# A change to a kernel

A Trainium2 kernel in raw Bass. Each change is traced through the code before it is run; then its result is given, and at the end why.

## The inputs

The reference program's inputs, by name, type and shape:

~~~text
x: float32 [128, 64, 128]
ctx_1024: float32 [128, 64, 128]
mask_BxSxS2_bf0: bool [128, 64, 64]
L0_attn_Wq: float32 [128, 128]
L0_attn_bq: float32 [128]
L0_attn_Wk: float32 [128, 128]
L0_attn_bk: float32 [128]
L0_attn_Wv: float32 [128, 128]
L0_attn_bv: float32 [128]
L0_attn_Wo: float32 [128, 128]
L0_attn_bo: float32 [128]
L0_xattn_Wq: float32 [128, 128]
L0_xattn_Wk: float32 [128, 128]
L0_xattn_Wv: float32 [128, 128]
L0_xattn_Wo: float32 [128, 128]
L0_ffn_W1: float32 [8, 512, 128]
L0_ffn_W2: float32 [8, 128, 512]
L0_ffn_Wr: float32 [8, 128]
~~~

## The kernel

This version passes the check below. Parts that the changes do not touch are left out, as marked.

~~~python
import numpy as np
import concourse.bass as bass
from concourse import mybir
from contextlib import ExitStack
F32, F16, BF16, U8, U32 = (mybir.dt.float32, mybir.dt.float16, mybir.dt.bfloat16, mybir.dt.uint8, mybir.dt.uint32)
ACT = mybir.ActivationFunctionType
ALU = mybir.AluOpType
AX = mybir.AxisListType
B, S, D = 128, 64, 128
TOK = B * S
P = 128
NT = TOK // P
GT = 4
GTOK = GT * P
G = NT // GT
GB = GTOK // S
HB = GB // 2
E, DFF, FC = 8, 512, 4
EPS = 1e-5
WS = 64.0
IWS = 1.0 / WS
BIG = float(2.0 ** 100)
class Layer:
    def __init__(self, name, heads, cross, w):
# ... lines 25 to 34 stand in the diff
    if isinstance(value, int) and value <= 0:
        return
    eng.wait_ge(sem, value)
def wait_apart(eng, sem, value, reached, count):
    value = value if isinstance(value, int) else eng.to_reg(value)
    eng.wait_ge(reached, count)
    wait(eng, sem, value)
def units(layer):
    return [(u // 2, u % 2) for u in range(layer.nh)]
def program(nc, x, ctx_in, mask, wstack, biases, w1, w2, wr, const, out):
    ctx = ExitStack()
    with ctx:
        def sb(name, shape, dt):
            return ctx.enter_context(nc.sbuf_tensor(name, shape, dt))
        def sem(name):
# ... lines 50 to 56 stand in the diff
        Wrf = sb("Wrf", [P, E], F32)
        Wrh = sb("Wrh", [P, E], F16)
        Wrl = sb("Wrl", [P, E], F16)
# ... lines 60 to 68 stand in the diff
        W2l = sb("W2l", [P, E * DFF], F16)
        wst = sb("wst", [P, E * DFF], F32)
        xth = [sb(f"xth{i}", [P, GTOK], F16) for i in range(2)]
        xtl = [sb(f"xtl{i}", [P, GTOK], F16) for i in range(2)]
# ... lines 73 to 86 stand in the diff
                vz[la.name, part] = [sb(f"vz_{la.name}_{part}{i}", [P, 2, GT * la.quads, 2, 2, la.dk + 1], F16)
                                     for i in range(2)]
# ... lines 89 to 95 stand in the diff
        atl = sb("atl", [P, GTOK], F16)
        xs = [sb(f"xs{i}", [P, GT, D], F32) for i in range(2)]
        z = sb("z", [P, GT, D], F32)
        z2 = sb("z2", [P, GT, D], F32)
        st = sb("st", [P, GT, 6], F32)
        mv = sb("mv", [P, GT, 2], F32)
        ve = sb("ve", [P, GT], F32)
        mhalf = sb("mhalf", [P, GT], F32)
        rstd = sb("rstd", [P, GT], F32)
        XTh = sb("XTh", [P, TOK], F16)
        XTl = sb("XTl", [P, TOK], F16)
        lg, prob, hot0, hot1 = (wst[:, n * NT * E:(n + 1) * NT * E].rearrange("p (t e) -> p t e", e=E) for n in range(4))
# ... lines 108 to 113 stand in the diff
        bank = [ctx.enter_context(nc.psum_tensor(f"bank{i}", [P, 512], F32)) for i in range(8)]
        SC, TB, PVB, M0, M1 = bank[0:2], bank[2:4], bank[4:6], bank[6], bank[7]
        ld_x = [sem("ld_x0"), sem("ld_x1")]
        ld_w, ld_w1, ld_w2 = sem("ld_w"), sem("ld_w1"), sem("ld_w2")
        pool_ready, prep, wh_done, w1_split, w2_split = (sem(n) for n in "pool_ready prep wh_done w1_split w2_split".split())
        var_eps = sem("var_eps")
# ... lines 120 to 126 stand in the diff
        f_h, f_si, f_sl, f_y, f_ac, f_st, f_mv, f_rs, f_fin, stored = (sem(n) for n in (
            "f_h f_si f_sl f_y f_ac f_st f_mv f_rs f_fin stored").split())
        block = ctx.enter_context(nc.Block())
        x_v = x.rearrange("b s d -> (b s) d").rearrange("(g t p) d -> g p t d", t=GT, p=P)
        c_v = ctx_in.rearrange("b s d -> (b s) d").rearrange("(g t p) d -> g p t d", t=GT, p=P)
        o_v = out.rearrange("b s d -> (b s) d").rearrange("(g t p) d -> g p t d", t=GT, p=P)
        m_v = mask.rearrange("(g b) q k -> g q b k", b=GB)
# ... lines 134 to 139 left out
        def expert_loop(eng, expert):
            def rest(g):
                with eng.Fori(1, E // 2) as j:
# ... lines 143 to 150 left out
                rest(g)
        def vsrc(la, b2_, jp):
            return M0[S * b2_:S * b2_ + S, :].rearrange("p (n j c d) -> p n j c d", j=2, c=2, d=la.dk)[:, :, jp]
        def vdst(la, part, i, b2_, jp):
            return vz[la.name, part][i][S * jp:S * jp + S, b2_, :, jp, :, 0:la.dk]
# ... lines 156 to 162 stand in the diff
            sp.dma_start(bf[1:2, :], biases).then_inc(ld_w, 16)
            for g in range(2):
                sp.dma_start(X[:, g * GT:(g + 1) * GT, :], x_v[g]).then_inc(ld_x[g], 16)
            with sp.Fori(1, G // 2) as j:
                for i in range(2):
                    wait_apart(sp, ld_x[i], 16 * j, ld_x[i], 16)
                    sp.dma_start(X[:, bass.ds((2 * j + i) * GT, GT), :], x_v[bass.ds(2 * j + i, 1)].rearrange("o p t d -> p (o t) d")).then_inc(ld_x[i], 16)
# ... lines 170 to 176 stand in the diff
            with sp.Fori(1, G // 2) as j:
                for i in range(2):
# ... lines 179 to 185 stand in the diff
            sp.wait_ge(stored, 16 * G)
        @block.gpsimd
# ... lines 188 to 196 stand in the diff
                        for par in range(2):
                            nc.gpsimd.memset(v[S * jp:S * jp + S, par, :, jp, :, la.dk:la.dk + 1], WS).then_inc(pool_ready, 1)
            def stage(g, i, done, transposed):
                wait_apart(pool, transposed, g - 1, pool_ready, POOL_READY)
                nc.gpsimd.tensor_copy(xs[i][:], X[:, bass.ds(g * GT, GT), :]).then_inc(done, 1)
            def inv_std(g, stats_done, before, done):
                wait_apart(pool, stats_done, g + 1, pool_ready, POOL_READY)
                nc.gpsimd.tensor_scalar(ve[:], mv[:, :, 1], EPS, None, ALU.add).then_inc(var_eps, 1)
# ... lines 205 to 212 stand in the diff
                def ahead(g, i):
                    if not la.cross:
                        wait_apart(pool, ld_x[i], 8 * (g - i) + 16, pool_ready, POOL_READY)
                    stage(g, i, s["xs"], s["xt"])
                    if la.cross:
                        convert(g, i)
                def body(g, i, first, last):
                    if not last:
                        ahead(g + 1, 1 - i)
                    if not first:
                        inv_std(g - 1, s["mv"], before, s["rs"])
                ahead(0, 0)
                over_groups(pool, body)
                inv_std(G - 1, s["mv"], before, s["rs"])
            pool.wait_ge(pool_ready, POOL_READY)
            attention(SELF, 0)
            pool.wait_ge(sems["self"]["fin"], G)
            attention(CROSS, G)
            pool.wait_ge(sems["cross"]["fin"], G)
            for g in range(2):
                nc.gpsimd.tensor_copy(xs[g][:], X[:, g * GT:(g + 1) * GT, :]).then_inc(r_xs, 1)
            with pool.Fori(1, G // 2) as j:
                for i in range(2):
                    wait_apart(pool, r_xt, 2 * j + i - 1, pool_ready, POOL_READY)
                    nc.gpsimd.tensor_copy(xs[i][:], X[:, bass.ds((2 * j + i) * GT, GT), :]).then_inc(r_xs, 1)
# ... lines 238 to 240 left out
        def _(pe):
            def three(out_, l, r, start=True, stop=True, last_inc=None, **kw):
                (lh, ll), (rh, rl) = l, r
                nc.tensor.matmul(out_, lh, rh, start=start, stop=False, **kw)
                nc.tensor.matmul(out_, lh, rl, start=False, stop=False, **kw)
                return nc.tensor.matmul(out_, ll, rh, start=False, stop=stop, **kw)
# ... lines 247 to 253 stand in the diff
                    for t in range(GT):
                        m = nc.tensor.transpose(M0[:, t * P:(t + 1) * P], xs[i][:, t, :], ident[:])
                    m.then_inc(s["xt"], 1)
                def CT(g, i):
                    pe.wait_ge(ld_c[i], 8 * (g - i) + 16)
                    wait(pe, s["zz"], g - 2)
                    for t in range(GT):
                        m = nc.tensor.transpose(M1[:, t * P:(t + 1) * P], cin[i][:, t, :], ident[:])
                    m.then_inc(s["ct"], 1)
                def proj(out_, w, r, bias, done):
                    m = three(out_, (Wh[:, w, :], Wl[:, w, :]), r, stop=bias is None)
                    if bias is not None:
                        m = nc.tensor.matmul(out_, b2[:, bias * D:(bias + 1) * D], ones2[:], start=False, stop=True)
                    m.then_inc(done, 1)
                def Qp(g, i):
                    pe.wait_ge(s["xl"], g + 1)
                    proj(M0[:], la.wq, (xth[i][:], xtl[i][:]), None if la.cross else 0, s["q"])
                def Kp(g, i):
                    if la.cross:
                        pe.wait_ge(s["cl"], g + 1)
                        proj(M1[:], la.wk, (cth[i][:], ctl[i][:]), None, s["k"])
                    else:
                        wait(pe, s["zz"], g - 2)
# ... lines 277 to 282 stand in the diff
                        m = three(M0[:, c], (src[0][:, c], src[1][:, c]), (Wh[:, la.wv, :], Wl[:, la.wv, :]), stop=la.cross)
                        if not la.cross:
                            m = nc.tensor.matmul(M0[:, c], ones2[:, 0:P], b2[:, 2 * D:3 * D], start=False, stop=True)
                    m.then_inc(s["v"], 1)
# ... lines 287 to 311 stand in the diff
                    wait(pe, s["pl"], n - 1)
                    for b in range(HB):
                        m = nc.tensor.transpose(TB[u % 2][:, b * P:(b + 1) * P], pr[u % 2][:, b * P:(b + 1) * P], ident[:])
                    m.then_inc(s["t"], 1)
                def values(g, u, i):
                    n = g * la.nh + u
                    quad, half = us[u]
                    pe.wait_ge(s["pl"], n + 1)
                    wait(pe, s["nm"], n - 1)
                    if u == 0:
                        pe.wait_ge(s["vl"], g + 1)
                    for b in range(HB):
                        bb = half * HB + b
                        c = slice(b * P, (b + 1) * P)
                        v = [vz[la.name, part][i][:, bb % 2, (bb // 2) * la.quads + quad].rearrange("p j c d -> p (j c d)") for part in "hl"]
                        m = three(PVB[u % 2][:, b * W:(b + 1) * W], (pth[u % 2][:, c], ptl[u % 2][:, c]), v)
                    m.then_inc(s["pv"], 1)
                def AT(g, i):
                    pe.wait_ge(s["nm"], (g + 1) * la.nh)
                    pe.wait_ge(s["kl"], min(g + 3, G) if isinstance(g, int) else g + 3)
                    for t in range(GT):
                        m = nc.tensor.transpose(M1[:, t * P:(t + 1) * P], at[i][:, t, :], ident[:])
                    m.then_inc(s["at"], 1)
                def O(g, i):
                    pe.wait_ge(s["al"], g + 1)
                    for t in range(GT):
                        c = slice(t * P, (t + 1) * P)
                        m = three(M1[:, c], (ath[:, c], atl[:, c]), (Wh[:, la.wo, :], Wl[:, la.wo, :]), stop=la.cross)
                        if not la.cross:
                            m = nc.tensor.matmul(M1[:, c], ones2[:, 0:P], b2[:, 3 * D:4 * D], start=False, stop=True)
                    m.then_inc(s["o"], 1)
                def body(g, i, first, last):
                    for u in range(la.nh):
# ... lines 345 to 358 stand in the diff
                            if la.cross and u == slot(la, "CT"):
                                CT(g + 1, 1 - i)
                            if u == slot(la, "QK"):
                                Qp(g + 1, 1 - i)
                                Kp(g + 1, 1 - i)
# ... lines 364 to 366 left out
                            AT(g - 1, 1 - i)
                XT(0, 0)
                if la.cross:
                    CT(0, 0)
                Qp(0, 0)
# ... lines 372 to 377 stand in the diff
                O(G - 1, 1)
            pe.wait_ge(prep, PREP)
            attention(SELF)
            pe.wait_ge(sems["self"]["fin"], G)
            attention(CROSS)
            pe.wait_ge(sems["cross"]["fin"], G)
            pe.wait_ge(prep, PREP)
            def route(g, i):
                tb, lb = bank[i], bank[2 + i]
                pe.wait_ge(r_xs, g + 1)
                for t in range(GT):
                    m = nc.tensor.transpose(tb[:, t * P:(t + 1) * P], xs[i][:, t, :], ident[:])
                m.then_inc(r_xt, 1)
                pe.wait_ge(r_xl, g + 1)
                for t in range(GT):
                    rows = [q[:, bass.ds(g * GTOK + t * P, P)] for q in (XTh, XTl)]
# ... lines 394 to 400 left out
            def up(g, e, f):
                n = g * (E * FC) + e * FC + f
                wait(pe, f_si, n - 3)
                cols = bass.ds(e * DFF + f * P, P)
                rows = [q[:, bass.ds(g * GTOK, GTOK)] for q in (XTh, XTl)]
                three(H[f][:], (W1h[:, cols], W1l[:, cols]), rows).then_inc(f_h, 1)
            def down(g, e, f, par):
                n = g * (E * FC) + e * FC + f
                pe.wait_ge(f_sl, n + 1)
                if f == 0:
                    wait(pe, f_ac, g * E + e - 1)
# ... lines 412 to 433 left out
        def _(act):
            act.wait_ge(ld_w, 96)
            nc.scalar.activation(Wh[:], Wf[:], ACT.Copy, scale=WS).then_inc(wh_done, 1)
            def attention(la):
                s = sems[la.name]
                us = units(la)
                def xh(g, i):
                    act.wait_ge(s["xt"], g + 1)
                    nc.scalar.activation(xth[i][:], M0[:], ACT.Copy).then_inc(s["xh"], 1)
                def ch(g, i):
                    act.wait_ge(s["ct"], g + 1)
                    nc.scalar.activation(cth[i][:], M1[:], ACT.Copy).then_inc(s["ch"], 1)
                def qkh(g, i):
# ... lines 447 to 453 stand in the diff
                        for jp in range(2):
# ... lines 455 to 462 stand in the diff
                def ah(g):
                    act.wait_ge(s["at"], g + 1)
# ... lines 465 to 475 stand in the diff
                            if la.cross and u == slot(la, "CT"):
                                ch(g + 1, 1 - i)
                            if u == slot(la, "QK"):
                                qkh(g + 1, 1 - i)
                            if u == slot(la, "V"):
                                vh(g + 1, 1 - i)
                        if u == slot(la, "AT") and not first:
                            ah(g - 1)
                xh(0, 0)
                if la.cross:
                    ch(0, 0)
                qkh(0, 0)
                vh(0, 0)
                ex(0, 0)
# ... lines 490 to 495 stand in the diff
                act.wait_ge(r_xt, g + 1)
                nc.scalar.activation(XTh[:, bass.ds(g * GTOK, GTOK)], bank[i][:], ACT.Copy).then_inc(r_xh, 1)
            with act.Fori(0, G // 2) as j:
                route(2 * j, 0)
                route(2 * j + 1, 1)
            act.wait_ge(r_sub, 1)
            nc.scalar.activation(prob, lg, ACT.Exp).then_inc(r_ex, 1)
            def silu(g, e, f):
                n = g * (E * FC) + e * FC + f
                act.wait_ge(f_h, n + 1)
                wait(act, f_sl, n - 3)
                nc.scalar.activation(s32[f][:], bank[f][:], ACT.Silu, scale=IWS)
                nc.scalar.activation(sh[f][:], bank[f][:], ACT.Silu, scale=IWS).then_inc(f_si, 1)
            def expert(g, e, par, first, head):
# ... lines 510 to 513 left out
        def _(dve):
            links = [0]
            def link(ins):
                links[0] += 1
                ins.then_inc(prep, 1)
                dve.wait_ge(prep, links[0])
            dve.wait_ge(ld_w, 96)
            dve.wait_ge(pool_ready, POOL_READY)
            dve.wait_ge(wh_done, 1)
# ... lines 523 to 534 stand in the diff
                nc.vector.tensor_scalar(dst_h[:], wst[:], WS, None, ALU.mult).then_inc(done, 1)
                dve.wait_ge(done, 1)
                nc.vector.scalar_tensor_tensor(out=dst_l[:], in0=wst[:], scalar=WS, in1=dst_h[:], op0=ALU.mult, op1=ALU.subtract).then_inc(done, 1)
            def attention(la):
# ... lines 539 to 545 stand in the diff
                    dve.wait_ge(s["xh"], g + 1)
                    nc.vector.tensor_tensor(xtl[i][:], M0[:], xth[i][:], ALU.subtract).then_inc(s["xl"], 1)
                def cl(g, i):
                    dve.wait_ge(s["ch"], g + 1)
                    nc.vector.tensor_tensor(ctl[i][:], M1[:], cth[i][:], ALU.subtract).then_inc(s["cl"], 1)
# ... lines 551 to 578 stand in the diff
                def norm(g, u, i):
                    n = g * la.nh + u
                    quad, half = us[u]
                    dve.wait_ge(s["pv"], n + 1)
                    pv = PVB[u % 2][:, 0:HB * W].rearrange("p (b jc e) -> p b jc e", b=HB, jc=4)
                    nc.vector.reciprocal(rc[u % 2][:], pv[:, :, :, la.dk]).then_inc(s["rc"], 1)
                    dve.wait_ge(s["rc"], n + 1)
                    for c in range(2):
                        for b2_ in range(2):
                            rows = slice(S * c, S * c + S)
                            src = PVB[u % 2][rows, 0:HB * W].rearrange("p (t b j c e) -> p t b j c e", t=HB // 2, b=2, j=2, c=2)[:, :, b2_, :, c, 0:la.dk]
                            r = rc[u % 2][rows].rearrange("p (t b) (j c) -> p t b j c", b=2, c=2)[:, :, b2_, :, c].unsqueeze(3).to_broadcast([S, HB // 2, 2, la.dk])
                            dst = at[i][S * b2_:S * b2_ + S, half * 2:half * 2 + 2, :].rearrange(
                                "p t (c n j e) -> p t c n j e", c=2, n=la.quads, j=2)[:, :, c, quad]
                            m = nc.vector.tensor_tensor(dst, src, r, ALU.mult)
                    m.then_inc(s["nm"], 1)
                def al(g):
                    dve.wait_ge(s["ah"], g + 1)
                    nc.vector.tensor_tensor(atl[:], M1[:], ath[:], ALU.subtract).then_inc(s["al"], 1)
                def xg(g):
                    return X[:, bass.ds(g * GT, GT), :]
                def stats(g):
                    dve.wait_ge(s["o"], g + 1)
                    nc.vector.scalar_tensor_tensor(out=z[:], in0=M1[:].rearrange("p (t d) -> p t d", t=GT), scalar=IWS, in1=xg(g),
                                                   op0=ALU.mult, op1=ALU.add).then_inc(s["zz"], 1)
                    dve.wait_ge(s["zz"], g + 1)
                    layer_stats(s["st"], s["mv"], g)
                def finish(g):
# ... lines 607 to 623 stand in the diff
                            if la.cross and u == slot(la, "CT"):
                                cl(g + 1, 1 - i)
                            if u == slot(la, "QK"):
                                qkl(g + 1, 1 - i)
                            if u == slot(la, "V"):
                                vl(g + 1, 1 - i)
                        if u == slot(la, "AT") and not first:
                            al(g - 1)
                        if u == slot(la, "O") and not first:
                            finish(g - 1)
                xl(0, 0)
                if la.cross:
# ... lines 636 to 642 stand in the diff
                stats(G - 1)
                finish(G - 1)
            def layer_stats(st_sem, mv_sem, g):
                for t in range(GT):
                    m = nc.vector.bn_stats(st[:, t, :], z[:, t, :])
                m.then_inc(st_sem, 1)
                wait_apart(dve, st_sem, g + 1, prep, PREP)
                for t in range(GT):
                    m = nc.vector.bn_aggr(mv[:, t, :], st[:, t, :])
# ... lines 652 to 661 left out
            def route(g, i):
                dve.wait_ge(r_xh, g + 1)
                cols = bass.ds(g * GTOK, GTOK)
                nc.vector.tensor_tensor(XTl[:, cols], bank[i][:], XTh[:, cols], ALU.subtract).then_inc(r_xl, 1)
                dve.wait_ge(r_lg, g + 1)
                nc.vector.tensor_scalar(lg[:, bass.ds(g * GT, GT), :], bank[2 + i][:, 0:GT * E].rearrange("p (t e) -> p t e", t=GT),
                                        IWS, None, ALU.mult).then_inc(r_lc, 1)
# ... lines 669 to 672 left out
            def each(v):
                return v.unsqueeze(2).to_broadcast([P, NT, E])
            link(nc.vector.tensor_reduce(rt[:, 0], lg, AX.X, ALU.max))
            nc.vector.tensor_tensor(lg, lg, each(rt[:, 0]), ALU.subtract).then_inc(r_sub, 1)
            dve.wait_ge(r_ex, 1)
# ... lines 678 to 684 stand in the diff
                link(nc.vector.tensor_tensor(hot[k], prob, each(top), ALU.is_equal))
                link(nc.vector.tensor_tensor(hot[k], hot[k], rank, ALU.mult))
                link(nc.vector.tensor_reduce(first, hot[k], AX.X, ALU.min))
                link(nc.vector.tensor_tensor(hot[k], rank, each(first), ALU.is_equal))
                if k == 0:
                    link(nc.vector.scalar_tensor_tensor(out=prob, in0=hot[k], scalar=-2.0, in1=prob, op0=ALU.mult, op1=ALU.add))
            link(nc.vector.tensor_tensor(rt[:, 0], rt[:, 3], rt[:, 4], ALU.add))
            link(nc.vector.reciprocal(rt[:, 1], rt[:, 0]))
            for k in range(2):
                link(nc.vector.scalar_tensor_tensor(out=rt[:, 5 + k], in0=rt[:, 3 + k], scalar=IWS, in1=rt[:, 1], op0=ALU.mult, op1=ALU.mult))
                link(nc.vector.tensor_tensor(hot[k], hot[k], each(rt[:, 5 + k]), ALU.mult))
            link(nc.vector.tensor_tensor(gate[:].rearrange("p g e t -> p g t e"), hot[0].rearrange("p (g t) e -> p g t e", t=GT),
                                         hot[1].rearrange("p (g t) e -> p g t e", t=GT), ALU.add))
            def low(g, e, f):
                n = g * (E * FC) + e * FC + f
                dve.wait_ge(f_si, n + 1)
                nc.vector.tensor_tensor(sl[f][:], s32[f][:], sh[f][:], ALU.subtract).then_inc(f_sl, 1)
            def add(g, e, par, fresh):
# ... lines 703 to 712 left out
            def out_norm(g):
                dve.wait_ge(f_ac, (g + 1) * E)
# ... lines 715 to 717 left out
                wait_apart(dve, f_st, g + 1, prep, PREP)
# ... lines 719 to 721 left out
            def out_fin(g):
                wait(dve, stored, g * 16)
# ... lines 724 to 727 left out
            def expert(g, e, par, first, head):
                low(g, e, 0)
                low(g, e, 1)
                if head and not first:
                    add(g - 1, E - 1, 1 - par, False)
                    out_norm(g - 1)
                elif not head:
                    add(g, e - 1, 1 - par, isinstance(e, int) and e == 1)
                low(g, e, 2)
                if head and not first:
                    out_fin(g - 1)
                low(g, e, 3)
            expert_loop(dve, expert)
# ... lines 741 to 748 stand in the diff
    return SLOTS[la.name][what]
def kernel(x, ctx_1024, mask_BxSxS2_bf0, L0_attn_Wq, L0_attn_bq, L0_attn_Wk, L0_attn_bk, L0_attn_Wv, L0_attn_bv, L0_attn_Wo,
           L0_attn_bo, L0_xattn_Wq, L0_xattn_Wk, L0_xattn_Wv, L0_xattn_Wo, L0_ffn_W1, L0_ffn_W2, L0_ffn_Wr):
    import concourse.bacc as bacc
    from concourse.bass_utils import run_bass_kernel_spmd
    def by_head_pair(w, la):
        w = np.asarray(w).reshape(la.quads, 2, 2, la.dk, D)
        return w.transpose(2, 0, 1, 3, 4).reshape(D, D)
    wstack = np.stack([np.asarray(w) for w in (
# ... lines 758 to 769 stand in the diff
        "w1": np.asarray(L0_ffn_W1).reshape(E * DFF, D).T,
        "w2": np.asarray(L0_ffn_W2).reshape(E, D, FC, P).transpose(3, 0, 2, 1).reshape(P, E * FC * D),
        "wr": np.asarray(L0_ffn_Wr).T, "const": const,
    }
    nc = bacc.Bacc("TRN2", target_bir_lowering=False, num_devices=1)
    feeds, args = {}, []
    for name, a in arrays.items():
        feeds[f"{name}_dram"] = np.ascontiguousarray(a)
        args.append(nc.dram_tensor(f"{name}_dram", a.shape, mybir.dt.from_np(a.dtype), kind="ExternalInput").ap())
    args.append(nc.dram_tensor("out_dram", (B, S, D), F32, kind="ExternalOutput").ap())
    program(nc, *args)
    return run_bass_kernel_spmd(nc, [feeds], core_ids=[0]).results[0]["out_dram"]
~~~

## The check

Each version is built for the chip and then run in the instruction-level simulator with its race detector on. The run must end, and the outputs must be finite and agree with the reference within bounds. A version can fail by a data race, a semaphore race, a deadlock, NaN or inf, wrong values, a read of memory that it has not written, or a refusal by the build. The simulator fills memory that was never written with NaN and refuses most reads of bytes that still belong to an earlier tile.

## Change 1, to the kernel above

~~~diff
--- before.py
+++ after.py
@@ -25,10 +25,13 @@
         self.name, self.cross = name, cross
         self.dk = D // heads
         self.quads = heads // 4
-        self.rows = D // self.quads
         self.nh = self.quads * 2
         self.wq, self.wk, self.wv, self.wo = w
+        self.qclasses = 4 if cross else 2
+        self.masks = 8 if cross else 0
         self.qscale = IWS * float(np.float32(self.dk ** -0.5))
+    def classes(self, quad):
+        return 2 * (quad // 2), 2 * (quad % 2)
 SELF = Layer("self", 8, False, (0, 1, 2, 3))
 CROSS = Layer("cross", 16, True, (4, 5, 6, 7))
 def wait(eng, sem, value):
@@ -50,7 +53,8 @@
             return ctx.enter_context(nc.semaphore(name))
         X = sb("X", [P, NT, D], F32)
         ident = sb("ident", [P, P], F32)
-        cst = sb("cst", [P, 16], F32)
+        cst = sb("cst", [P, 24], F32)
+        msc = sb("msc", [P, 16], F32)
         Wf = sb("Wf", [P, 8, D], F32)
         Wh = sb("Wh", [P, 8, D], F16)
         Wl = sb("Wl", [P, 8, D], F16)
@@ -60,9 +64,10 @@
         bf = sb("bf", [2, 4 * D], F32)
         bh = sb("bh", [2, 4 * D], F16)
         bl = sb("bl", [2, 4 * D], F32)
-        b2 = sb("b2", [2, 4 * D], F16)
-        ones2 = sb("ones2", [2, GTOK], F16)
-        negI = sb("negI", [S, 2 * S], BF16)
+        b2 = sb("b2", [P, 4 * D], F16)
+        ones2 = sb("ones2", [P, GTOK], F16)
+        bigI = sb("bigI", [P, P], BF16)
+        negI = sb("negI", [P, P], BF16)
         W1h = sb("W1h", [P, E * DFF], F16)
         W1l = sb("W1l", [P, E * DFF], F16)
         W2h = sb("W2h", [P, E * DFF], F16)
@@ -73,14 +78,14 @@
         cin = [sb(f"cin{i}", [P, GT, D], F32) for i in range(2)]
         cth = [sb(f"cth{i}", [P, GTOK], F16) for i in range(2)]
         ctl = [sb(f"ctl{i}", [P, GTOK], F16) for i in range(2)]
-        mraw = [sb(f"mraw{i}", [S, GB, S], U8) for i in range(2)]
-        mbf = [sb(f"mbf{i}", [S, GB, S], BF16) for i in range(2)]
+        mraw = [sb(f"mraw{i}", [P, GB, S], U8) for i in range(2)]
+        mbf = [sb(f"mbf{i}", [P, GB, S], BF16) for i in range(2)]
         qh = sb("qh", [P, GTOK], F16)
         ql = sb("ql", [P, GTOK], F16)
         qzh = [sb(f"qzh{i}", [P, GB, 4, S], F16) for i in range(2)]
         qzl = [sb(f"qzl{i}", [P, GB, 4, S], F16) for i in range(2)]
-        kh = [sb(f"kh{i}", [P, GTOK], F16) for i in range(2)]
-        kl = [sb(f"kl{i}", [P, GTOK], F16) for i in range(2)]
+        kh = sb("kh", [P, GTOK], F16)
+        kl = sb("kl", [P, GTOK], F16)
         vz = {}
         for la in (SELF, CROSS):
             for part in "hl":
@@ -89,7 +94,7 @@
         pr = [sb(f"pr{i}", [P, 512], F32) for i in range(2)]
         pth = [sb(f"pth{i}", [P, 512], F16) for i in range(2)]
         ptl = [sb(f"ptl{i}", [P, 512], F16) for i in range(2)]
-        mx = [sb(f"mx{i}", [P, 8], F32) for i in range(2)]
+        mx = [sb(f"mx{i}", [P, 8], BF16) for i in range(2)]
         rc = [sb(f"rc{i}", [P, HB, 4], F32) for i in range(2)]
         at = [sb(f"at{i}", [P, GT, D], F32) for i in range(2)]
         ath = sb("ath", [P, GTOK], F16)
@@ -108,6 +113,8 @@
         hot = (hot0, hot1)
         rt = wst[:, 4 * NT * E:4 * NT * E + 7 * NT].rearrange("p (r t) -> p r t", t=NT)
         gate = sb("gate", [P, G, E, GT], F32)
+        kzh, kzl = ([XTh[:, n * 4 * GTOK:(n + 1) * 4 * GTOK].rearrange("p (b c s) -> p b c s", b=GB, c=4) for n in (m, m + 1)]
+                    for m in (0, 2))
         s32 = pr + [xs[i][:].rearrange("p t d -> p (t d)") for i in range(2)]
         sh = pth + xth
         sl = ptl + xtl
@@ -120,7 +127,7 @@
         ld_c = [sem("ld_c0"), sem("ld_c1")]
         ld_m = [sem("ld_m0"), sem("ld_m1")]
         mask_done = sem("mask_done")
-        NAMES = ("xs xt xh xl ct ch cl q qh ql qz k kh kl v vh vl s mx sub ex t ph pl pv rc nm at ah al o zz st mv rs fin").split()
+        NAMES = ("xs xt xh xl ct ch cl q qh ql k kh klo kl qz kz v vh vl s mx inj ex t ph pl pv rc nm at ah al o zz st mv rs fin").split()
         sems = {la.name: {n: sem(f"{la.name}_{n}") for n in NAMES} for la in (SELF, CROSS)}
         r_xt, r_xh, r_xl, r_lg, r_lc = sem("r_xt"), sem("r_xh"), sem("r_xl"), sem("r_lg"), sem("r_lc")
         r_xs, r_sub, r_ex = sem("r_xs"), sem("r_sub"), sem("r_ex")
@@ -156,7 +163,7 @@
         @block.sync
         def _(sp):
             sp.dma_start(ident[:], const[:, 0:P]).then_inc(ld_w, 16)
-            sp.dma_start(cst[:], const[:, P:P + 16]).then_inc(ld_w, 16)
+            sp.dma_start(cst[:], const[:, P:P + 24]).then_inc(ld_w, 16)
             sp.dma_start(Wf[:], wstack.rearrange("w p d -> p w d")).then_inc(ld_w, 16)
             sp.dma_start(Wrf[:], wr).then_inc(ld_w, 16)
             sp.dma_start(bf[0:1, :], biases).then_inc(ld_w, 16)
@@ -170,7 +177,8 @@
             sp.dma_start(wst[:], w1).then_inc(ld_w1, 16)
             for g in range(2):
                 sp.dma_start(cin[g][:], c_v[g]).then_inc(ld_c[g], 16)
-                sp.dma_start(mraw[g][:], m_v[g]).then_inc(ld_m[g], 16)
+                for c in range(2):
+                    sp.dma_start(mraw[g][S * c:S * c + S], m_v[g]).then_inc(ld_m[g], 16)
             sp.wait_ge(w1_split, 2)
             sp.dma_start(wst[:], w2).then_inc(ld_w2, 16)
             sc = sems["cross"]
@@ -179,7 +187,8 @@
                     wait_apart(sp, sc["ct"], 2 * j + i - 1, ld_x[i], 16)
                     sp.dma_start(cin[i][:], c_v[bass.ds(2 * j + i, 1)].rearrange("o p t d -> p (o t) d")).then_inc(ld_c[i], 16)
                     wait_apart(sp, mask_done, 2 * j + i - 1, ld_x[i], 16)
-                    sp.dma_start(mraw[i][:], m_v[bass.ds(2 * j + i, 1)].rearrange("o q b k -> q (o b) k")).then_inc(ld_m[i], 16)
+                    for c in range(2):
+                        sp.dma_start(mraw[i][S * c:S * c + S], m_v[bass.ds(2 * j + i, 1)].rearrange("o q b k -> q (o b) k")).then_inc(ld_m[i], 16)
             with sp.Fori(0, G) as g:
                 wait_apart(sp, f_fin, g + 1, ld_x[0], 16)
                 sp.dma_start(o_v[bass.ds(g, 1)].rearrange("o p t d -> p (o t) d"), z[:]).then_inc(stored, 16)
@@ -188,9 +197,10 @@
         def _(pool):
             nc.gpsimd.memset(ones2[:], 1.0).then_inc(pool_ready, 1)
             nc.gpsimd.memset(mhalf[:], -0.5).then_inc(pool_ready, 1)
+            nc.gpsimd.memset(b2[:], 0.0).then_inc(pool_ready, 1)
             zeroed = [nc.gpsimd.memset(v[:].rearrange("p a b c d e -> p (a b c d e)"), 0.0).then_inc(pool_ready, 1)
                       for pair in vz.values() for v in pair]
-            pool.wait_ge(pool_ready, 2 + len(zeroed))
+            pool.wait_ge(pool_ready, 3 + len(zeroed))
             for la in (SELF, CROSS):
                 for v in vz[la.name, "h"]:
                     for jp in range(2):
@@ -205,8 +215,9 @@
                 pool.wait_ge(var_eps, before + g + 1)
                 nc.gpsimd.tensor_tensor(rstd[:], ve[:], mhalf[:], ALU.pow).then_inc(done, 1)
             def convert(g, i):
-                wait_apart(pool, ld_m[i], 8 * (g - i) + 16, pool_ready, POOL_READY)
-                wait_apart(pool, sems["cross"]["s"], (g - 1) * CROSS.nh, pool_ready, POOL_READY)
+                wait_apart(pool, ld_m[i], 16 * (g - i) + 32, pool_ready, POOL_READY)
+                if not isinstance(g, int) or g >= 2:
+                    wait_apart(pool, sems["cross"]["s"], (g - 1) * CROSS.nh, pool_ready, POOL_READY)
                 nc.gpsimd.tensor_copy(mbf[i][:], mraw[i][:]).then_inc(mask_done, 1)
             def attention(la, before):
                 s = sems[la.name]
@@ -247,7 +258,7 @@
             def attention(la):
                 s = sems[la.name]
                 us = units(la)
-                R, W = la.rows, 4 * (la.dk + 1)
+                W = 4 * (la.dk + 1)
                 def XT(g, i):
                     pe.wait_ge(s["xs"], g + 1)
                     wait(pe, s["vl"], g)
@@ -277,6 +288,7 @@
                         proj(M1[:], la.wk, (xth[i][:], xtl[i][:]), 1, s["k"])
                 def Vp(g, i):
                     pe.wait_ge(s["ql"], g + 1)
+                    pe.wait_ge(s["qz"], g + 1)
                     src = (cth[i], ctl[i]) if la.cross else (xth[i], xtl[i])
                     for t in range(GT):
                         c = slice(t * P, (t + 1) * P)
@@ -287,25 +299,29 @@
                 def scores(g, u, i):
                     n = g * la.nh + u
                     quad, half = us[u]
-                    wait(pe, s["sub"], n - 1)
+                    qc, kc = la.classes(quad)
+                    wait(pe, s["ex"], n - 1)
                     if u == 0:
                         pe.wait_ge(s["kl"], g + 1)
-                    r = slice(quad * R, (quad + 1) * R)
+                        pe.wait_ge(s["kz"], g + 1)
                     bnk = SC[u % 2]
                     if la.cross:
                         if u == 0:
                             pe.wait_ge(mask_done, g + 1)
-                        nc.tensor.matmul(bnk[:].rearrange("p (b j k) -> p b j k", b=HB, j=2), negI[:],
-                                         mbf[i][:, half * HB:(half + 1) * HB, :].unsqueeze(2).to_broadcast([S, HB, 2, S]),
+                        nc.tensor.matmul(bnk[:].rearrange("p (b j k) -> p b j k", b=HB, j=2), bigI[:],
+                                         mbf[i][:, half * HB:(half + 1) * HB, :].unsqueeze(2).to_broadcast([P, HB, 2, S]),
                                          start=True, stop=False, skip_group_check=True)
                     for b in range(HB):
                         bb = half * HB + b
-                        for jp in range(2):
-                            o = bnk[:, b * P + jp * S:b * P + (jp + 1) * S]
-                            lh, ll = (q[i][r, bb, 2 * jp:2 * jp + 2, :].rearrange("p c s -> p (c s)") for q in (qzh, qzl))
-                            rh, rl = (k[i][r, bb * S:(bb + 1) * S] for k in (kh, kl))
-                            m = three(o, (lh, ll), (rh, rl), start=not la.cross, skip_group_check=la.cross)
+                        l = [q[i][:, bb, qc:qc + 2, :].rearrange("p c s -> p (c s)") for q in (qzh, qzl)]
+                        r = [k[i][:, bb, kc:kc + 2, :].rearrange("p c s -> p (c s)") for k in (kzh, kzl)]
+                        m = three(bnk[:, b * P:(b + 1) * P], l, r, start=not la.cross, skip_group_check=True)
                     m.then_inc(s["s"], 1)
+                def less_max(g, u):
+                    pe.wait_ge(s["mx"], g * la.nh + u + 1)
+                    nc.tensor.matmul(SC[u % 2][:].rearrange("p (r k) -> p r k", k=S), negI[:],
+                                     mx[u % 2][:].unsqueeze(2).to_broadcast([P, 8, S]),
+                                     start=False, stop=True, skip_group_check=True).then_inc(s["inj"], 1)
                 def flip(g, u, i):
                     n = g * la.nh + u
                     pe.wait_ge(s["ex"], n + 1)
@@ -345,14 +361,18 @@
                         if u == slot(la, "O") and not first:
                             O(g - 1, 1 - i)
                         if u + 1 < la.nh:
-                            scores(g, u + 1, i)
+                            less_max(g, u + 1)
                         elif not last:
-                            scores(g + 1, 0, 1 - i)
-                        flip(g, u, i)
+                            less_max(g + 1, 0)
                         if u > 0:
                             values(g, u - 1, i)
                         elif not first:
                             values(g - 1, la.nh - 1, 1 - i)
+                        flip(g, u, i)
+                        if u + 2 < la.nh:
+                            scores(g, u + 2, i)
+                        elif not last:
+                            scores(g + 1, u + 2 - la.nh, 1 - i)
                         if not last:
                             if u == slot(la, "XT"):
                                 XT(g + 1, 1 - i)
@@ -372,6 +392,8 @@
                 Kp(0, 0)
                 Vp(0, 0)
                 scores(0, 0, 0)
+                scores(0, 1, 0)
+                less_max(0, 0)
                 over_groups(pe, body)
                 values(G - 1, la.nh - 1, 1)
                 AT(G - 1, 1)
@@ -447,7 +469,15 @@
                     act.wait_ge(s["q"], g + 1)
                     nc.scalar.activation(qh[:], M0[:], ACT.Copy, scale=la.qscale).then_inc(s["qh"], 1)
                     act.wait_ge(s["k"], g + 1)
-                    nc.scalar.activation(kh[i][:], M1[:], ACT.Copy, scale=IWS).then_inc(s["kh"], 1)
+                    nc.scalar.activation(kh[:], M1[:], ACT.Copy, scale=IWS).then_inc(s["kh"], 1)
+                    for c in range(la.qclasses):
+                        m = nc.scalar.activation(qzh[i][:, :, c, :], M0[:].rearrange("p (b s) -> p b s", b=GB), ACT.Copy,
+                                                 scale=msc[:, la.masks + c:la.masks + c + 1])
+                    m.then_inc(s["qz"], 1)
+                    for c in range(4):
+                        m = nc.scalar.activation(kzh[i][:, :, c, :], M1[:].rearrange("p (b s) -> p b s", b=GB), ACT.Copy,
+                                                 scale=msc[:, la.masks + 4 + c:la.masks + 5 + c])
+                    m.then_inc(s["kz"], 1)
                 def vh(g, i):
                     act.wait_ge(s["v"], g + 1)
                     for b2_ in range(2):
@@ -455,8 +485,8 @@
                             m = nc.scalar.activation(vdst(la, "h", i, b2_, jp), vsrc(la, b2_, jp), ACT.Copy)
                     m.then_inc(s["vh"], 1)
                 def ex(g, u):
-                    act.wait_ge(s["sub"], g * la.nh + u + 1)
-                    nc.scalar.activation(pr[u % 2][:], pr[u % 2][:], ACT.Exp).then_inc(s["ex"], 1)
+                    act.wait_ge(s["inj"], g * la.nh + u + 1)
+                    nc.scalar.activation(pr[u % 2][:], SC[u % 2][:], ACT.Exp).then_inc(s["ex"], 1)
                 def ph(g, u):
                     act.wait_ge(s["t"], g * la.nh + u + 1)
                     nc.scalar.activation(pth[u % 2][:], TB[u % 2][:], ACT.Copy).then_inc(s["ph"], 1)
@@ -465,11 +495,11 @@
                     nc.scalar.activation(ath[:], M1[:], ACT.Copy).then_inc(s["ah"], 1)
                 def body(g, i, first, last):
                     for u in range(la.nh):
-                        ph(g, u)
                         if u + 1 < la.nh:
                             ex(g, u + 1)
                         elif not last:
                             ex(g + 1, 0)
+                        ph(g, u)
                         if not last:
                             if u == slot(la, "XT"):
                                 xh(g + 1, 1 - i)
@@ -490,6 +520,7 @@
                 over_groups(act, body)
                 ah(G - 1)
             act.wait_ge(pool_ready, POOL_READY)
+            act.wait_ge(prep, PREP)
             attention(SELF)
             attention(CROSS)
             def route(g, i):
@@ -523,12 +554,15 @@
             link(nc.vector.scalar_tensor_tensor(out=Wl[:], in0=Wf[:], scalar=WS, in1=Wh[:], op0=ALU.mult, op1=ALU.subtract))
             link(nc.vector.tensor_scalar(Wrh[:], Wrf[:], WS, None, ALU.mult))
             link(nc.vector.scalar_tensor_tensor(out=Wrl[:], in0=Wrf[:], scalar=WS, in1=Wrh[:], op0=ALU.mult, op1=ALU.subtract))
-            link(nc.vector.tensor_scalar(negI[:, 0:S], ident[0:S, 0:S], -BIG, None, ALU.mult))
-            link(nc.vector.tensor_scalar(negI[:, S:2 * S], ident[0:S, 0:S], -BIG, None, ALU.mult))
+            link(nc.vector.tensor_scalar(bigI[:], ident[:], -BIG, None, ALU.mult))
+            link(nc.vector.tensor_scalar(negI[:], ident[:], -1.0, None, ALU.mult))
+            for la in (SELF, CROSS):
+                link(nc.vector.tensor_scalar(msc[:, la.masks:la.masks + 4], cst[:, la.masks:la.masks + 4], la.qscale, None, ALU.mult))
+                link(nc.vector.tensor_scalar(msc[:, la.masks + 4:la.masks + 8], cst[:, la.masks + 4:la.masks + 8], IWS, None, ALU.mult))
             link(nc.vector.tensor_scalar(bh[:], bf[:], WS, None, ALU.mult))
             link(nc.vector.scalar_tensor_tensor(out=bl[:], in0=bf[:], scalar=WS, in1=bh[:], op0=ALU.mult, op1=ALU.subtract))
             link(nc.vector.tensor_scalar(bf[:], bl[:], ident[0:2, 1:2], None, ALU.mult))
-            link(nc.vector.scalar_tensor_tensor(out=b2[:], in0=bh[:], scalar=ident[0:2, 0:1], in1=bf[:], op0=ALU.mult, op1=ALU.add))
+            link(nc.vector.scalar_tensor_tensor(out=b2[0:2, :], in0=bh[:], scalar=ident[0:2, 0:1], in1=bf[:], op0=ALU.mult, op1=ALU.add))
             assert links[0] == PREP
             def split_w(dst_h, dst_l, ready, done):
                 dve.wait_ge(ready, 16)
@@ -539,7 +573,6 @@
                 s = sems[la.name]
                 us = units(la)
                 W = 4 * (la.dk + 1)
-                hm = cst[:, 4:8] if la.cross else cst[:, 0:4]
                 def low(dst, psum, high, scale, done):
                     nc.vector.scalar_tensor_tensor(out=dst, in0=psum, scalar=scale, in1=high, op0=ALU.mult, op1=ALU.subtract).then_inc(done, 1)
                 def xl(g, i):
@@ -551,28 +584,27 @@
                 def qkl(g, i):
                     dve.wait_ge(s["qh"], g + 1)
                     low(ql[:], M0[:], qh[:], la.qscale, s["ql"])
-                    for hc in range(4):
-                        nc.vector.tensor_scalar(qzh[i][:, :, hc, :], qh[:].rearrange("p (b s) -> p b s", b=GB), hm[:, hc:hc + 1], None, ALU.mult)
+                    dve.wait_ge(s["kh"], g + 1)
+                    low(kl[:], M1[:], kh[:], IWS, s["klo"])
                     dve.wait_ge(s["ql"], g + 1)
-                    for hc in range(4):
-                        m = nc.vector.tensor_scalar(qzl[i][:, :, hc, :], ql[:].rearrange("p (b s) -> p b s", b=GB), hm[:, hc:hc + 1], None, ALU.mult)
-                    m.then_inc(s["qz"], 1)
-                    dve.wait_ge(s["kh"], g + 1)
-                    low(kl[i][:], M1[:], kh[i][:], IWS, s["kl"])
+                    for c in range(la.qclasses):
+                        nc.vector.tensor_scalar(qzl[i][:, :, c, :], ql[:].rearrange("p (b s) -> p b s", b=GB),
+                                                cst[:, la.masks + c:la.masks + c + 1], None, ALU.mult)
+                    dve.wait_ge(s["klo"], g + 1)
+                    for c in range(4):
+                        m = nc.vector.tensor_scalar(kzl[i][:, :, c, :], kl[:].rearrange("p (b s) -> p b s", b=GB),
+                                                    cst[:, la.masks + 4 + c:la.masks + 5 + c], None, ALU.mult)
+                    m.then_inc(s["kl"], 1)
                 def vl(g, i):
                     dve.wait_ge(s["vh"], g + 1)
                     for b2_ in range(2):
                         for jp in range(2):
                             m = nc.vector.tensor_tensor(vdst(la, "l", i, b2_, jp), vsrc(la, b2_, jp), vdst(la, "h", i, b2_, jp), ALU.subtract)
                     m.then_inc(s["vl"], 1)
-                def soft(g, u):
+                def top(g, u):
                     n = g * la.nh + u
                     dve.wait_ge(s["s"], n + 1)
-                    sc = SC[u % 2][:].rearrange("p (r k) -> p r k", k=S)
-                    nc.vector.tensor_reduce(mx[u % 2][:], sc, AX.X, ALU.max).then_inc(s["mx"], 1)
-                    dve.wait_ge(s["mx"], n + 1)
-                    nc.vector.tensor_tensor(pr[u % 2][:].rearrange("p (r k) -> p r k", k=S), sc,
-                                            mx[u % 2][:].unsqueeze(2).to_broadcast([P, 8, S]), ALU.subtract).then_inc(s["sub"], 1)
+                    nc.vector.tensor_reduce(mx[u % 2][:], SC[u % 2][:].rearrange("p (r k) -> p r k", k=S), AX.X, ALU.max).then_inc(s["mx"], 1)
                 def pl(g, u):
                     dve.wait_ge(s["ph"], g * la.nh + u + 1)
                     nc.vector.tensor_tensor(ptl[u % 2][:], TB[u % 2][:], pth[u % 2][:], ALU.subtract).then_inc(s["pl"], 1)
@@ -607,17 +639,17 @@
                     layer_norm(s["rs"], g, xg(g), s["fin"])
                 def body(g, i, first, last):
                     for u in range(la.nh):
-                        if u + 1 < la.nh:
-                            soft(g, u + 1)
-                        elif not last:
-                            soft(g + 1, 0)
                         if u == slot(la, "O") and not first:
                             stats(g - 1)
-                        pl(g, u)
                         if u > 0:
                             norm(g, u - 1, i)
                         elif not first:
                             norm(g - 1, la.nh - 1, 1 - i)
+                        pl(g, u)
+                        if u + 2 < la.nh:
+                            top(g, u + 2)
+                        elif not last:
+                            top(g + 1, u + 2 - la.nh)
                         if not last:
                             if u == slot(la, "XT"):
                                 xl(g + 1, 1 - i)
@@ -636,7 +668,8 @@
                     cl(0, 0)
                 qkl(0, 0)
                 vl(0, 0)
-                soft(0, 0)
+                top(0, 0)
+                top(0, 1)
                 over_groups(dve, body)
                 norm(G - 1, la.nh - 1, 1)
                 al(G - 1)
@@ -678,7 +711,7 @@
             link(nc.vector.tensor_reduce(rt[:, 1], prob, AX.X, ALU.add))
             link(nc.vector.reciprocal(rt[:, 2], rt[:, 1]))
             link(nc.vector.tensor_tensor(prob, prob, each(rt[:, 2]), ALU.mult))
-            rank = cst[:, 8:16].unsqueeze(1).to_broadcast([P, NT, E])
+            rank = cst[:, 16:24].unsqueeze(1).to_broadcast([P, NT, E])
             for k in range(2):
                 top, first = rt[:, 3 + k], rt[:, 5 + k]
                 link(nc.vector.tensor_reduce(top, prob, AX.X, ALU.max))
@@ -741,8 +774,8 @@
             add(G - 1, E - 1, 1, False)
             out_norm(G - 1)
             out_fin(G - 1)
-POOL_READY = 8 + 4 * 4 + 2
-PREP = 9
+POOL_READY = 8 + 4 * 4 + 3
+PREP = 13
 SLOTS = {"self": {"XT": 0, "QK": 1, "V": 2, "AT": 2, "O": 3},
          "cross": {"XT": 0, "CT": 1, "QK": 2, "V": 3, "AT": 4, "O": 6}}
 def slot(la, what):
@@ -758,12 +791,15 @@
         L0_attn_Wq, L0_attn_Wk, L0_attn_Wv, by_head_pair(L0_attn_Wo, SELF),
         np.asarray(L0_xattn_Wq).T, np.asarray(L0_xattn_Wk).T, np.asarray(L0_xattn_Wv).T, by_head_pair(np.asarray(L0_xattn_Wo).T, CROSS))])
     biases = np.concatenate([np.asarray(b) for b in (L0_attn_bq, L0_attn_bk, L0_attn_bv, L0_attn_bo)]).reshape(1, 4 * D)
-    const = np.zeros((P, P + 16), np.float32)
+    const = np.zeros((P, P + 24), np.float32)
     const[:, 0:P] = np.eye(P)
-    for n, la in enumerate((SELF, CROSS)):
-        for hc in range(4):
-            const[:, P + 4 * n + hc] = (np.arange(P) % la.rows) // la.dk == hc
-    const[:, P + 8:P + 16] = np.arange(E) - E
+    for la in (SELF, CROSS):
+        head = np.arange(P) // la.dk
+        quad, pair, second = head // 4, head % 4 // 2, head % 2
+        for c in range(4):
+            const[:, P + la.masks + c] = 2 * (quad // 2) + second == c
+            const[:, P + la.masks + 4 + c] = 2 * (quad % 2) + pair == c
+    const[:, P + 16:P + 24] = np.arange(E) - E
     arrays = {
         "x": np.asarray(x), "ctx_in": np.asarray(ctx_1024), "mask": np.asarray(mask_BxSxS2_bf0),
         "wstack": wstack, "biases": biases,
~~~

### Trace

1. Diff, in order.
- Layer: drops `rows`; adds `qclasses` (2 self, 4 cross), `masks` (0, 8) and `classes(quad)`.
- Buffers: `cst` 24 wide, new `msc`; `b2`, `ones2`, `mraw`, `mbf` on 128 partitions; `bigI`, `negI` [P,P] BF16; `kh`/`kl` single; `mx` BF16; `kzh`/`kzl` are views of `XTh`.
- Semaphores: `sub` goes; `klo`, `kz`, `inj` come. `POOL_READY` and `PREP` change.
- SP: masks load twice (partitions 0-63 and 64-127). Pool: memset of `b2`; `convert` waits for 32 per group.
- PE: scores contract over 128 rows; new `less_max` into banks 0/1; new order; `Vp` waits for `qz`.
- ACT: makes `qzh`, `kzh` from banks 6/7; `ex` reads SC. DVE: makes `qzl`, `kzl`; `soft` becomes `top`.
- Host: constant masks; rank moves to columns 16:24.

2. Counts. The links are Wl, Wrh, Wrl (3), bigI, negI (5), four msc (9), then bh, bl, bf, b2 (13), matching `PREP = 13`. Pool: 3 plain memsets, 8 `vz` buffers, 2·2·2·2 = 16 ones fills, total 27 = 8+16+3. Both match.

3. Does every new name have a writer before its reader? `msc` is written by links, and ACT gains `act.wait_ge(prep, PREP)`. `b2` rows 2-127 are zeroed on Pool; DVE writes rows 0-1 after `pool_ready`. With `ones2` all ones, the 126 zero rows add nothing. `kzh[i]` takes slices n = 0, 1 and `kzl[i]` n = 2, 3, each 2048 of the 8192 columns of `XTh`: disjoint. Routing writes `XTh` only after `r_xt`, behind `r_xs`, behind Pool's `wait_ge(sems["cross"]["fin"], G)`. Closed.

4. Are heads selected correctly? For self, quad 1: `classes` gives qc = 0, kc = 2. Query class `second` covers both quads; key class 2+pair covers quad 1 only. The product leaves one head, rows (second, s), columns (pair, k), the former layout. For cross, quad 2: qc = 2 admits quads 2 and 3, kc = 0 admits quads 0 and 2, leaving quad 2. Host masks agree.

5. Mask loads. Group 2 on buffer 0 waits for 16·2+32 = 64: four DMAs of 16, all needed. SP reissues only after `mask_done`, and the total demanded is the full count. `convert(2)` waits for `s` ≥ 8, which is all of group 0's scores, before overwriting `mbf[0]`. Closed.

6. Could the new order deadlock? Self, nh = 4. PE prologue issues scores 0, scores 1, less_max 0; DVE issues top 0, top 1; ACT issues ex 0. At u = 0, PE runs less_max(1) (needs top 1, already issued), flip(0) (needs ex 0), scores(2) (needs ex 0). At u = 2 comes scores(g+1, 0), needing `kl` and `kz` of g+1; QK ran at u = 1 on all three engines. At u = 3 less_max(g+1,0) needs the top issued at u = 2. Cross has QK at 2 and that scores call at 6. `norm(u-1)` before `pl(u)` needs values(u-1), which PE issues before flip(u). No cycle appears. On the last trip the `elif not last` guards drop the lookahead on each engine.

7. Buffer reuse. `ex(n)` overwrites `pr[n%2]`: ACT has already passed `ph(n-2)`, which waits for `t`, after flip(n-2). `top(n+2)` overwrites `mx` after `s` of n+2, later in PE order than less_max(n). `scores(n)` waits for `ex` ≥ n-1, so SC was read. Single `kh` is rewritten after `k`, behind `xl` of that group, after DVE's previous `low`.

8. M1 reuse: could AT overwrite M1 while ACT's `kz` still reads it? AT waits for `kl`, not `kz`. Self: scores(g+1,0) precedes AT at u = 2 and waits for `kz`. Cross: AT at u = 4 follows flip(g,4), which waits for `ex` of u = 4, issued on ACT at u = 3 after `qkh` at u = 2. ScalarE's queue is strict FIFO, so those reads are past.

9. Bank sharing by reads. After `qh`, DVE runs `low(ql[:], M0[:], ...)`, while ACT goes on through `kh` to `qzh` reads of M0 without waiting for DVE. Likewise `kzh` reads M1 beside DVE's `klo` read. The Trainium skill's PSUM page says a ScalarE read and a VectorE read in one bank and quadrant at once also collide. Nothing orders these pairs, so a conflict is possible; it depends on timing, and both are reads. Kept as a second candidate.

10. Is the subtraction of the maximum legal and exact enough? The bf16 rounding of `mx` shifts a whole row, and softmax cancels that. For a fully masked row the maximum is -2^100, exact in bf16, and adding 2^100 gives 0. The product with identity zeros is finite. Harmless, provided the matmul accumulates.

11. Does `less_max` accumulate? It writes all 512 columns with `start=False, stop=True`. Cross first: the mask matmul writes all 512 columns with `start=True`, and every score has `start=not la.cross` = False. All bits in the bank are set, so less_max adds. Correct.

12. Self: no mask matmul, and each of four batches calls `three(bnk[:, b * P:(b + 1) * P], l, r, start=not la.cross, ...)` with start True. The PSUM page states that a starting matmul clears the written-bits over the whole 2 KiB bank in the quadrants it writes, not just its columns. The output covers 128 partitions, so all four quadrants.
- b = 0: bank cleared, bits set on columns 0-127; its three products add properly.
- b = 1: bits of 0-127 cleared, data kept; bits set on 128-255.
- b = 2: only 256-383 set.
- b = 3: only 384-511 set.
Formerly this was harmless: DVE read the data and nothing accumulated later. Now less_max finds columns 0-383 clear and overwrites them with -max; only 384-511 become score - max. `skip_group_check=True` changes no bits.

13. Effect: `ex` then gives exp(-max) in each of the 64 columns of a row's segment for batches 0-2 of each half. Normalisation makes these uniform weights, so self-attention averages V for three of four batches. Row maxima of scaled scores are moderate, so the exponentials should stay finite. The error enters X and passes to cross attention, routing and the output.

14. Weighing: waits, counts and layouts close. The cleared bits in self-attention are certain on every schedule and give finite wrong numbers without an error. The unordered reads of M0 and M1 are only a possible conflict. The forecast is a failure by wrong values.

Verdict before the run: it gives wrong values (chance of passing: 9 in 100).

### Result

The version failed with a data race.

~~~text
PsumBankConflict: PSUM bank conflict (core 0): Activation READ(bank6) and the earlier DVE READ(bank6) both use PSUM bank 6, partitions 0-31, and nothing orders them: the earlier instruction is DVE instruction #15 and engine Activation is only synchronized with DVE instructions through #14.
Prior Instruction I-4570 : DVE TensorScalarPtr wait:S[self_qh]>=1 out=[dt.float16@ql_set:[[512, 128], [1, 512]]] in=[dt.float32@bank6_set:[[512, 128], [1, 512]], 0.00390625, dt.float16@qh_set:[[512, 128], [1, 512]]] op0=AluOpType.mult reverse0=False op1=AluOpType.subtract reverse1=False apply_transpose=False is_tensor_scalar_addr=False is_scalar_tensor_tensor=True is_tensor_tensor_scan=False negate_second_output=False  update:S[self_ql]++1
Current Instruction I-3808 : ACT Activation out=[dt.float16@qzh0_set:[[2048, 128], [256, 8], [1, 64]]] in=[dt.float32@bank6_set:[[512, 128], [1, 512]], 0, dt.float32@msc_set:[[16, 128], [1, 1]], 0] func=ActivationFunctionType.Copy 
~~~

## Trying a fix

Step 9 found it: the prior I-4570 is DVE's `low(ql[:], M0[:], ...)`, the current I-3808 is ACT's first `qzh` copy, both reading bank6. ACT needs `ql` before `qzh`, and `klo` before `kzh` on bank7. Step 12's start flag is mended too.

~~~diff
--- before.py
+++ after.py
@@ -316,5 +316,5 @@
                         l = [q[i][:, bb, qc:qc + 2, :].rearrange("p c s -> p (c s)") for q in (qzh, qzl)]
                         r = [k[i][:, bb, kc:kc + 2, :].rearrange("p c s -> p (c s)") for k in (kzh, kzl)]
-                        m = three(bnk[:, b * P:(b + 1) * P], l, r, start=not la.cross, skip_group_check=True)
+                        m = three(bnk[:, b * P:(b + 1) * P], l, r, start=not la.cross and b == 0, skip_group_check=True)
                     m.then_inc(s["s"], 1)
                 def less_max(g, u):
@@ -471,8 +471,10 @@
                     act.wait_ge(s["k"], g + 1)
                     nc.scalar.activation(kh[:], M1[:], ACT.Copy, scale=IWS).then_inc(s["kh"], 1)
+                    act.wait_ge(s["ql"], g + 1)
                     for c in range(la.qclasses):
                         m = nc.scalar.activation(qzh[i][:, :, c, :], M0[:].rearrange("p (b s) -> p b s", b=GB), ACT.Copy,
                                                  scale=msc[:, la.masks + c:la.masks + c + 1])
                     m.then_inc(s["qz"], 1)
+                    act.wait_ge(s["klo"], g + 1)
                     for c in range(4):
                         m = nc.scalar.activation(kzh[i][:, :, c, :], M1[:].rearrange("p (b s) -> p b s", b=GB), ACT.Copy,
~~~

Both DVE low-part reads now finish before ACT rereads their banks. `kh` is issued before either wait, so DVE can supply `ql` and `klo` without a cycle. In self-attention only batch 0 clears the bank; later batches overwrite clear columns, and `less_max` then finds every bit set. New waits add no increments. What remains is a hidden conflict elsewhere in the new order, or in a left-out line. Chance of passing: 84 in 100.

The patched version passed the check.

The run confirms the patched version, which was not run on a chip. The patch cures the race: ACT's masked rereads now follow DVE's reads on both banks. The masked copies could instead be made from `qh[:]` and `kh[:]` in SBUF with unscaled masks, once ACT has waited for `qh` and `kh`. Neither the `klo` wait nor the `b == 0` flag was tested alone, so no run proves that either was needed.

## Why change 1 failed

Two engines' accesses to one bank and quadrant need an order, reads included. Before the change ACT's last read of each bank in `qkh` raised the semaphore that DVE awaited. The change adds ACT reads of both banks after those semaphores, with no wait for DVE's reads.

A chip can be harmed: the Trainium skill's PSUM page measures overlapping ScalarE and VectorE reads there as `PSUM_COLLISION` with wrong data. Whether the two reads here would overlap on a chip was not measured.

The trace in hindsight. Step 9 found the exact pair and the missing wait. Step 14 went wrong by ranking it as "only a possible conflict", and step 9 prepared that with "it depends on timing, and both are reads". Step 14's "waits, counts and layouts close" was also false, since step 9 had found reads that no wait orders, and its forecast named the wrong fault. It was assumed that the check needs an actual overlap. The check includes a race detector, and the message objects because "nothing orders them": a missing order is certain on every schedule.

The race also comes first, since the outputs can be compared only after the run has ended. `qkh(0, 0)` and `qkl(0, 0)` stand in the prologue, and `scores(0, 0, 0)` needs `kl` and `kz` from them, so the unordered reads come before the first `less_max` on any schedule.

The bits fault of step 12 follows from the PSUM page, but no run shows it: the failing run stopped earlier, and the patched version already had it mended. There `start=not la.cross and b == 0` clears the bank once in each `scores` call of self-attention, and the later batches of that call find clear bits in disjoint columns.

To carry over. When a change adds a PSUM access on one engine, look for an order between it and every access by another engine to the same bank and quadrant, reads included. A semaphore raised before the added access does not order what another engine does after awaiting it. Under a race detector, rank a missing order as certain, and ahead of wrong values, which are judged only on the outputs.
